# Pacing of the GpSimd row scatters into the slot-ordered DRAM buffers

A Trainium2 kernel in raw Bass, reviewed for correctness before it was run.

## The reference

~~~python
import numpy as np
import jax
import jax.numpy as jnp
def _softmax(x, axis=-1):
    return jax.nn.softmax(x, axis=axis)
def _gelu(x):
    return jax.nn.gelu(x, approximate=True)
def _silu(x):
    return jax.nn.silu(x)
def _sigmoid(x):
    return jax.nn.sigmoid(x)
def _layernorm(x, axis=-1, eps=1e-05):
    m = jnp.mean(x, axis=axis, keepdims=True)
    v = jnp.var(x, axis=axis, keepdims=True)
    return (x - m) / jnp.sqrt(v + eps)
def _scatter_add(tgt, idx, src, axis=0):
    return tgt.at[idx].add(src)
def _segment_sum(src, seg, n):
    return jax.ops.segment_sum(src, seg, n)
kernel_name = 'mk_macaron_d1_jaxref_r8_b676f5'
def setup_inputs(seed: int=0):
    np.random.seed(seed)
    _w = jnp.asarray
    def _L0_attn_setup():
        import jax, jax.numpy as jnp
        import numpy as np
        import math
        B, S, D, H, DH = (4, 256, 128, 8, 64)
        SCALE = 1.0 / math.sqrt(DH)
        EPS = 1e-08
        def _xavier(key, shape, gain):
            std = gain * np.sqrt(2.0 / (shape[0] + shape[1]))
            return (jax.random.normal(key, shape, jnp.float32) * std).astype(jnp.float32)
        def _stable_lse(a, b):
            m = jnp.maximum(a, b)
            return m + jnp.log1p(jnp.exp(-jnp.abs(a - b)))
        key = jax.random.key(seed)
        ks = jax.random.split(key, 7)
        return {'x': jax.random.normal(ks[0], (B, S, D), jnp.float32), 'W_q': _xavier(ks[1], (H * DH, D), 0.1), 'W_k': _xavier(ks[2], (H * DH, D), 0.1), 'W_v': _xavier(ks[3], (D, D), 1.0), 'W_alpha_w': jax.random.normal(ks[4], (H * DH, D), jnp.float32) * 0.01, 'W_alpha_b': jnp.ones((H * DH,), jnp.float32), 'W_o': _xavier(ks[5], (D, D), 0.1)}
    _L0_attn_in = _L0_attn_setup()
    def _L0_ffn_setup():
        import jax, jax.numpy as jnp
        import numpy as np
        LATENT = 128
        LEAF_W = 64
        DEPTH = 4
        N_LEAVES = 2 ** DEPTH
        N_NODES = 2 ** DEPTH - 1
        B, S = (4, 256)
        def _fff_params(key, prefix):
            ks = jax.random.split(key, 4)
            d, h, l, n = (LATENT, LEAF_W, N_LEAVES, N_NODES)
            s_in = 1.0 / np.sqrt(d).astype(np.float32)
            s_h = 1.0 / np.sqrt(h).astype(np.float32)
            return {f'{prefix}_node_w': jax.random.normal(ks[0], (n, d), jnp.float32) * s_in, f'{prefix}_node_b': jax.random.normal(ks[1], (n,), jnp.float32) * s_in, f'{prefix}_w1': jax.random.normal(ks[2], (l, d, h), jnp.float32) * s_in, f'{prefix}_b1': jnp.zeros((l, h), jnp.float32), f'{prefix}_w2': jax.random.normal(ks[3], (l, h, d), jnp.float32) * s_h, f'{prefix}_b2': jnp.zeros((l, d), jnp.float32)}
        def _fff(x, node_w, node_b, w1, b1, w2, b2):
            Bx, Sx, D = x.shape
            xf = x.reshape(-1, D)
            N = xf.shape[0]
            cur = jnp.zeros((N,), jnp.int32)
            for _ in range(DEPTH):
                pw = node_w[cur]
                score = jnp.einsum('nd,nd->n', xf, pw) + node_b[cur]
                cur = 2 * cur + 1 + (score >= 0).astype(jnp.int32)
            leaf = cur - N_NODES
            sel = jax.nn.one_hot(leaf, N_LEAVES, dtype=xf.dtype)
            hidden_all = jax.nn.relu(jnp.einsum('nd,ldh->lnh', xf, w1) + b1[:, None, :])
            hidden = hidden_all * sel.T[:, :, None]
            out = jnp.einsum('lnh,lho->no', hidden, w2) + sel @ b2
            return out.reshape(Bx, Sx, D)
        key = jax.random.key(seed)
        kx, kq, kk, kv = jax.random.split(key, 4)
        inp = {'x': jax.random.normal(kx, (B, S, LATENT), jnp.float32)}
        inp.update(_fff_params(kq, 'q'))
        inp.update(_fff_params(kk, 'k'))
        inp.update(_fff_params(kv, 'v'))
        return inp
    _L0_ffn_in = _L0_ffn_setup()
    _d = {'L0_attn_x': _L0_attn_in['x'], 'L0_attn_W_q': _L0_attn_in['W_q'], 'L0_attn_W_k': _L0_attn_in['W_k'], 'L0_attn_W_v': _L0_attn_in['W_v'], 'L0_attn_W_alpha_w': _L0_attn_in['W_alpha_w'], 'L0_attn_W_alpha_b': _L0_attn_in['W_alpha_b'], 'L0_attn_W_o': _L0_attn_in['W_o'], 'L0_ffn_q_node_w': _L0_ffn_in['q_node_w'], 'L0_ffn_q_node_b': _L0_ffn_in['q_node_b'], 'L0_ffn_q_w1': _L0_ffn_in['q_w1'], 'L0_ffn_q_b1': _L0_ffn_in['q_b1'], 'L0_ffn_q_w2': _L0_ffn_in['q_w2'], 'L0_ffn_q_b2': _L0_ffn_in['q_b2'], 'L0_ffn_k_node_w': _L0_ffn_in['k_node_w'], 'L0_ffn_k_node_b': _L0_ffn_in['k_node_b'], 'L0_ffn_k_w1': _L0_ffn_in['k_w1'], 'L0_ffn_k_b1': _L0_ffn_in['k_b1'], 'L0_ffn_k_w2': _L0_ffn_in['k_w2'], 'L0_ffn_k_b2': _L0_ffn_in['k_b2'], 'L0_ffn_v_node_w': _L0_ffn_in['v_node_w'], 'L0_ffn_v_node_b': _L0_ffn_in['v_node_b'], 'L0_ffn_v_w1': _L0_ffn_in['v_w1'], 'L0_ffn_v_b1': _L0_ffn_in['v_b1'], 'L0_ffn_v_w2': _L0_ffn_in['v_w2'], 'L0_ffn_v_b2': _L0_ffn_in['v_b2']}
    _x0 = _d['L0_attn_x']
    _d['L0_attn_x'] = jax.random.normal(jax.random.fold_in(jax.random.key(seed), 1), (8, 1024, 128), dtype=_x0.dtype)
    del _x0
    return _d
def reference(L0_attn_x, L0_attn_W_q, L0_attn_W_k, L0_attn_W_v, L0_attn_W_alpha_w, L0_attn_W_alpha_b, L0_attn_W_o, L0_ffn_q_node_w, L0_ffn_q_node_b, L0_ffn_q_w1, L0_ffn_q_b1, L0_ffn_q_w2, L0_ffn_q_b2, L0_ffn_k_node_w, L0_ffn_k_node_b, L0_ffn_k_w1, L0_ffn_k_b1, L0_ffn_k_w2, L0_ffn_k_b2, L0_ffn_v_node_w, L0_ffn_v_node_b, L0_ffn_v_w1, L0_ffn_v_b1, L0_ffn_v_w2, L0_ffn_v_b2):
    def _L0_attn_ref(x, W_q, W_k, W_v, W_alpha_w, W_alpha_b, W_o):
        import jax, jax.numpy as jnp
        import numpy as np
        import math
        B, S, D, H, DH = (4, 256, 128, 8, 64)
        SCALE = 1.0 / math.sqrt(DH)
        EPS = 1e-08
        def _xavier(key, shape, gain):
            std = gain * np.sqrt(2.0 / (shape[0] + shape[1]))
            return (jax.random.normal(key, shape, jnp.float32) * std).astype(jnp.float32)
        def _stable_lse(a, b):
            m = jnp.maximum(a, b)
            return m + jnp.log1p(jnp.exp(-jnp.abs(a - b)))
        Bx, Sx, _ = x.shape
        q = (x @ W_q.T).reshape(Bx, Sx, H, DH)
        k = (x @ W_k.T).reshape(Bx, Sx, H, DH)
        v = x @ W_v.T
        b = (q * k).sum(-1) * SCALE
        alpha = (x @ W_alpha_w.T + W_alpha_b).reshape(Bx, Sx, H, DH)
        a = -jax.nn.softplus(alpha).sum(-1)
        vs = jnp.sign(v)
        vs = jnp.where(vs == 0, jnp.ones_like(vs), vs)
        vl = jnp.log(jnp.abs(v) + EPS)
        ln0 = b[:, 0]
        nm0 = b[:, 0, :, None] + vl[:, 0, None, :]
        sg0 = jnp.broadcast_to(vs[:, 0, None, :], nm0.shape)
        y0 = (sg0 * jnp.exp(nm0 - ln0[..., None])).sum(-2)
        def step(carry, inp):
            ln, nm, sg = carry
            a_t, b_t, vl_t, vs_t = inp
            ln = _stable_lse(a_t + ln, b_t)
            dec = a_t[..., None] + nm
            new = b_t[..., None] + vl_t[:, None, :]
            m = jnp.maximum(dec, new)
            ssum = sg * jnp.exp(dec - m) + vs_t[:, None, :] * jnp.exp(new - m)
            nsg = jnp.sign(ssum)
            nsg = jnp.where(nsg == 0, jnp.ones_like(nsg), nsg)
            nm = m + jnp.log(jnp.abs(ssum) + EPS)
            y = (nsg * jnp.exp(nm - ln[..., None])).sum(-2)
            return ((ln, nm, nsg), y)
        xs = (jnp.moveaxis(a[:, 1:], 1, 0), jnp.moveaxis(b[:, 1:], 1, 0), jnp.moveaxis(vl[:, 1:], 1, 0), jnp.moveaxis(vs[:, 1:], 1, 0))
        _, ys = jax.lax.scan(step, (ln0, nm0, sg0), xs)
        y = jnp.concatenate([y0[:, None, :], jnp.moveaxis(ys, 0, 1)], axis=1)
        return y @ W_o.T
    def _L0_ffn_ref(x, q_node_w, q_node_b, q_w1, q_b1, q_w2, q_b2, k_node_w, k_node_b, k_w1, k_b1, k_w2, k_b2, v_node_w, v_node_b, v_w1, v_b1, v_w2, v_b2):
        import jax, jax.numpy as jnp
        import numpy as np
        LATENT = 128
        LEAF_W = 64
        DEPTH = 4
        N_LEAVES = 2 ** DEPTH
        N_NODES = 2 ** DEPTH - 1
        B, S = (4, 256)
        def _fff_params(key, prefix):
            ks = jax.random.split(key, 4)
            d, h, l, n = (LATENT, LEAF_W, N_LEAVES, N_NODES)
            s_in = 1.0 / np.sqrt(d).astype(np.float32)
            s_h = 1.0 / np.sqrt(h).astype(np.float32)
            return {f'{prefix}_node_w': jax.random.normal(ks[0], (n, d), jnp.float32) * s_in, f'{prefix}_node_b': jax.random.normal(ks[1], (n,), jnp.float32) * s_in, f'{prefix}_w1': jax.random.normal(ks[2], (l, d, h), jnp.float32) * s_in, f'{prefix}_b1': jnp.zeros((l, h), jnp.float32), f'{prefix}_w2': jax.random.normal(ks[3], (l, h, d), jnp.float32) * s_h, f'{prefix}_b2': jnp.zeros((l, d), jnp.float32)}
        def _fff(x, node_w, node_b, w1, b1, w2, b2):
            Bx, Sx, D = x.shape
            xf = x.reshape(-1, D)
            N = xf.shape[0]
            cur = jnp.zeros((N,), jnp.int32)
            for _ in range(DEPTH):
                pw = node_w[cur]
                score = jnp.einsum('nd,nd->n', xf, pw) + node_b[cur]
                cur = 2 * cur + 1 + (score >= 0).astype(jnp.int32)
            leaf = cur - N_NODES
            sel = jax.nn.one_hot(leaf, N_LEAVES, dtype=xf.dtype)
            hidden_all = jax.nn.relu(jnp.einsum('nd,ldh->lnh', xf, w1) + b1[:, None, :])
            hidden = hidden_all * sel.T[:, :, None]
            out = jnp.einsum('lnh,lho->no', hidden, w2) + sel @ b2
            return out.reshape(Bx, Sx, D)
        q = _fff(x, q_node_w, q_node_b, q_w1, q_b1, q_w2, q_b2)
        k = _fff(x, k_node_w, k_node_b, k_w1, k_b1, k_w2, k_b2)
        v = _fff(x, v_node_w, v_node_b, v_w1, v_b1, v_w2, v_b2)
        scale = 1.0 / np.sqrt(LATENT).astype(np.float32)
        attn = jax.nn.softmax(jnp.einsum('bqd,bkd->bqk', q, k) * scale, axis=-1)
        return jnp.einsum('bqk,bkd->bqd', attn, v)
    x = L0_attn_x
    x = x + 0.5 * _L0_ffn_ref(_layernorm(x, axis=-1), L0_ffn_q_node_w, L0_ffn_q_node_b, L0_ffn_q_w1, L0_ffn_q_b1, L0_ffn_q_w2, L0_ffn_q_b2, L0_ffn_k_node_w, L0_ffn_k_node_b, L0_ffn_k_w1, L0_ffn_k_b1, L0_ffn_k_w2, L0_ffn_k_b2, L0_ffn_v_node_w, L0_ffn_v_node_b, L0_ffn_v_w1, L0_ffn_v_b1, L0_ffn_v_w2, L0_ffn_v_b2)
    x = x + _L0_attn_ref(_layernorm(x, axis=-1), L0_attn_W_q, L0_attn_W_k, L0_attn_W_v, L0_attn_W_alpha_w, L0_attn_W_alpha_b, L0_attn_W_o)
    x = x + 0.5 * _L0_ffn_ref(_layernorm(x, axis=-1), L0_ffn_q_node_w, L0_ffn_q_node_b, L0_ffn_q_w1, L0_ffn_q_b1, L0_ffn_q_w2, L0_ffn_q_b2, L0_ffn_k_node_w, L0_ffn_k_node_b, L0_ffn_k_w1, L0_ffn_k_b1, L0_ffn_k_w2, L0_ffn_k_b2, L0_ffn_v_node_w, L0_ffn_v_node_b, L0_ffn_v_w1, L0_ffn_v_b1, L0_ffn_v_w2, L0_ffn_v_b2)
    return x
_drawn_inputs = setup_inputs
def setup_inputs(seed=0):
    import zlib
    import numpy as np
    out = dict(_drawn_inputs(seed))
    spreads = {'L0_attn_W_alpha_b': (1.0, 0.6),
     'L0_ffn_q_b1': (0.0, 0.8),
     'L0_ffn_q_b2': (0.0, 0.8),
     'L0_ffn_k_b1': (0.0, 0.8),
     'L0_ffn_k_b2': (0.0, 0.8),
     'L0_ffn_v_b1': (0.0, 0.705),
     'L0_ffn_v_b2': (0.0, 0.388)}
    factors = {'L0_attn_W_q': 173.2,
     'L0_attn_W_k': 64.0,
     'L0_ffn_q_node_w': 7.2,
     'L0_ffn_q_node_b': 8.0,
     'L0_ffn_q_w1': 8.0,
     'L0_ffn_q_w2': 6.968,
     'L0_ffn_k_node_w': 7.017,
     'L0_ffn_k_node_b': 8.0,
     'L0_ffn_k_w1': 8.0,
     'L0_ffn_k_w2': 7.061,
     'L0_ffn_v_node_b': 3.609,
     'L0_attn_W_alpha_w': 8.0}
    for name, (base, spread) in spreads.items():
        noise = np.random.default_rng([zlib.crc32(name.encode()), seed]).standard_normal(out[name].shape)
        drawn = base * np.exp(spread * noise) if base else spread * noise
        out[name] = jnp.asarray(drawn.astype(out[name].dtype))
    for name, factor in factors.items():
        out[name] = (out[name] * factor).astype(out[name].dtype)
    return out
~~~

## The kernel before

This version passed the check below.

Parts that the change does not touch are left out, as marked.

~~~python
from contextlib import ExitStack
import concourse.bass as bass
from concourse import mybir
P = 128
D = 128
S = 1024
NB = 8
GB = 4
NG = NB // GB
TB = S // P
NT = GB * TB
NF = 3
NL = 16
FL = NF * NL
HID = 64
NN = NL - 1
N45 = NF * NN
SLOTS = -(-(NT + NL - 1) // 4) * 4
QUADS = SLOTS // 4
NQ = NF * QUADS
WCOL = 196
H = 8
DH = 64
HD = H * DH
GH = GB * H
RING = 3
LN_EPS = 1e-5
EPS = 1e-8
ATT_SCALE = 1.0 / float(D) ** 0.5
MIX_SCALE = 1.0 / float(DH) ** 0.5
FAR = -1.0e30
ALU = mybir.AluOpType
ACT = mybir.ActivationFunctionType
# ... lines 34 to 37 left out
AX_X = mybir.AxisListType.X
FORDER = (1, 0, 2)
C = 32
CQ = P // C
C_ID = 0
C_THR = C_ID + P
C_RST16 = C_THR + NT
C_SLOT = C_RST16 + FL
C_F16 = C_SLOT + 1
C_TS = C_F16 + NF
C_BLK = C_TS + C
C_ROWS = C_BLK + CQ
C_OWN = C_ROWS + CQ
C_ONE = C_OWN + GH * CQ
C_KEPT = C_ONE + 1
C_NEGL = C_KEPT
C_SEL = C_NEGL + P
C_END = C_SEL + H * P
COST = {
# ... lines 57 to 69 left out
EITHER = ("ACT", "DVE")
SEEN = {"PE": 0.25, "ACT": 0.1, "DVE": 0.1, "POOL": 0.1, "SP": 2.3}
RSUM = 4
RMAX = 3
TURN = 0.22
SPELL = 3.4
LOW, HIGH, GAP = 0.2, 0.7, 0.6
RANK = {"route": (0, 1, 0, 1), "scatter": (0, 1, 2, 3), "leaves": (0, 1, 2, 1), "attention": (0, 1, 2, 2), "project": (0, 1), "recur": (0, 1)}
# ... lines 78 to 410 left out
def build_kernel(nc, io):
    ctx = ExitStack()
    def sb(name, shape, dt):
        return ctx.enter_context(nc.sbuf_tensor(name, shape, dt))
    def sem(name):
        return ctx.enter_context(nc.semaphore(name))
    order, uses, turns = plan()
    pairs = [ctx.enter_context(nc.psum_tensor(f"pair{i}", [P, 2, 512], F32)) for i in range(2)]
    singles = [ctx.enter_context(nc.psum_tensor(f"one{i}", [P, 512], F32)) for i in range(4)]
# ... lines 420 to 432 left out
    xs = {(g, f): nc.dram_tensor(f"xs{g}{f}", [SLOTS * P, D], F32, kind="Internal").ap() for g in range(NG) for f in range(NF)}
    ys = {(g, f): nc.dram_tensor(f"ys{g}{f}", [SLOTS * P, D], F32, kind="Internal").ap() for g in range(NG) for f in range(NF)}
# ... lines 435 to 452 left out
    X = sb("X", [P, NB * TB, D], F32)
    XH = [sb(f"XH{g}", [P, NT, D], F32) for g in range(NG)]
# ... lines 455 to 497 left out
    HW = TB * C
# ... lines 499 to 512 left out
    wd = [nc.dram_tensor(f"wd{m}", [GH, S], F32, kind="Internal").ap() for m in range(NG)]
    s_x = [sem(f"s_x{b}") for b in range(NB)]
    s_const = sem("s_const")
    s_mixw = sem("s_mixw")
    s_zeroed = {(g, f): sem(f"s_zeroed{g}{f}") for g in range(NG) for f in range(NF)}
    s_scat = {(g, f): sem(f"s_scat{g}{f}") for g in range(NG) for f in range(NF)}
    s_xq = [sem(f"s_xq{i}") for i in range(RING)]
    s_wl = [[sem(f"s_wl{i}_{q}") for q in range(4)] for i in range(RING)]
    s_yst = [sem(f"s_yst{i}") for i in range(2)]
    s_raw = [sem(f"s_raw{i}") for i in range(5)]
    s_val = [sem(f"s_val{i}") for i in range(2)]
    s_out = sem("s_out")
    s_wout = sem("s_wout")
    s_win = sem("s_win")
    s_var = sem("s_var")
    s_mvar = sem("s_mvar")
    s_norm = sem("s_norm")
    s_cum = sem("s_cum")
    s_base = sem("s_base")
    s_slot = sem("s_slot")
    s_pos = sem("s_pos")
    s_negmax = sem("s_negmax")
    s_xm = sem("s_xm")
    s_tok = [sem("s_tok_a"), sem("s_tok_b")]
    s_ra = sem("s_ra")
    s_rb = sem("s_rb")
    s_decay = sem("s_decay")
    s_uin = sem("s_uin")
    s_wcz = sem("s_wcz")
    s_zero = sem("s_zero")
    s_wch = sem("s_wch")
    s_wcl = sem("s_wcl")
    s_run = sem("s_run")
    s_last = sem("s_last")
    s_half = sem("s_half")
    s_const_ok = sem("s_const_ok")
    s_memset = sem("s_memset")
    s_mixw_ok = sem("s_mixw_ok")
    s_vec = sem("s_vec")
    s_rstd = sem("s_rstd")
    s_mrstd = sem("s_mrstd")
    s_kh = sem("s_kh")
    s_qh = sem("s_qh")
    s_mth = sem("s_mth")
    s_soft = sem("s_soft")
    s_turned = sem("s_turned")
    s_ea = sem("s_ea")
    s_eb = sem("s_eb")
    s_act = sem("s_act")
    s_pv = sem("s_pv")
    s_len = sem("s_len")
    s_pend = sem("s_pend")
    s_prods = sem("s_prods")
    s_block = sem("s_block")
    n_q = GB * TB
    gathers = fetch_order()
    n_raw = len(gathers)
    fetched = {what: r for r, what in enumerate(gathers)}
    def raw_no(j, f, i):
        return j * n_raw + fetched[f, i]
    def raw_turn(j, r):
        f, i = gathers[r]
        return ("q", j, i) if f == 0 else ("k", j, i // TB, (i % TB) // 4)
    def sync(e):
        w = Waits(e)
        ids = {}
        def load_x(j, k):
            g, (fi, u) = j % 2, divmod(k, QUADS)
            f, kk = FORDER[fi], j * NQ + k
            if k >= RING:
                w.wait_ge(*full("xt", j, k - RING))
            elif j:
                w.wait_ge(*full("xt", j - 1, NQ - RING + k))
            w.wait_ge(s_scat[g, f], 16 * NT * (j // 2 + 1))
            c0 = u * 4 * P
            e.dma_start(xq[kk % RING][:], xs[g, f][c0:c0 + 4 * P].rearrange("(t p) d -> p t d", p=P)).then_inc(s_xq[kk % RING], 16)
        def load_w(j, k):
            g, (fi, u) = j % 2, divmod(k, QUADS)
            f, kk = FORDER[fi], j * NQ + k
            if u % 2 == 0:
                w.wait_ge(*empty("leaf", j, f))
                _, ids[k] = nc.values_load_multi_w_load_instructions(
                    leaf[g][0:1, f, u * 4:u * 4 + 8], engines=[mybir.EngineType.SP], min_val=0, max_val=FL - 1,
                    skip_runtime_bounds_check_because="the table is clamped to its 48 rows where it is made")
            row, q0 = (ids[k - 1], 4) if u % 2 else (ids[k], 0)
            if k >= RING:
                w.wait_ge(*full("y", j, k - RING))
            elif j:
                w.wait_ge(*full("y", j - 1, NQ - RING + k))
            for q in range(4):
                e.dma_start(wl[kk % RING][:, q, :], io["wp"][bass.ds(row[q0 + q], 1)].rearrange("o p c -> p (o c)")).then_inc(s_wl[kk % RING][q], 16)
        def store_y(j, k):
            g, (fi, u) = j % 2, divmod(k, QUADS)
            kk, c0 = j * NQ + k, u * 4 * P
            w.wait_ge(*empty("y", j, k))
            e.dma_start(ys[g, FORDER[fi]][c0:c0 + 4 * P].rearrange("(t p) d -> p t d", p=P), yo[kk % 2][:]).then_inc(s_yst[kk % 2], 16)
        xv = io["x"].rearrange("b (t p) d -> p (b t) d", p=P)
        out = io["out"].rearrange("b (t p) d -> p (b t) d", p=P)
        e.dma_start(cst[:], io["cst"][:, 0:C_KEPT]).then_inc(s_const, 16)
        e.dma_start(staged, io["cst"][:, C_KEPT:C_END]).then_inc(s_const, 16)
        for g in range(NG):
            for b in range(g * GB, (g + 1) * GB):
                e.dma_start(X[:, b * TB:(b + 1) * TB, :], xv[:, b * TB:(b + 1) * TB, :]).then_inc(s_x[b], 16)
                if b == 0:
                    e.dma_start(nodew[:], io["nodew"]).then_inc(s_const, 16)
                    e.dma_start(nodeb[:], io["nodeb"].partition_broadcast(P)).then_inc(s_const, 16)
            w.wait_ge(s_memset, 1)
            for f in FORDER:
                zv = xs[g, f].rearrange("(n p r) d -> n p (r d)", p=P, r=8)
                for n in range(SLOTS // 8):
                    e.dma_start(zv[n], zeros).then_inc(s_zeroed[g, f], 16)
        for step, *a in order["SP"]:
            if step == "w":
                load_w(*a)
            elif step == "x":
                load_x(*a)
            elif step == "y":
                store_y(*a)
            elif step == "mixw":
                v0 = v[0][:].rearrange("p t d -> p (t d)")
                v1 = v[1][:].rearrange("p t d -> p (t d)")
                e.dma_start(wo[:], io["wo"]).then_inc(s_mixw, 16)
                e.dma_start(v1[:, 512:640], io["wv"]).then_inc(s_mixw, 16)
                e.dma_start(v1[0:1, 640:1024], io["alpha_b"][:, 0:384]).then_inc(s_mixw, 16)
                e.dma_start(bias_row, io["alpha_b"][:, 384:512]).then_inc(s_mixw, 16)
                e.dma_start(v0, io["wqka"][:, 0:1024]).then_inc(s_mixw, 16)
                e.dma_start(v1[:, 0:512], io["wqka"][:, 1024:1536]).then_inc(s_mixw, 16)
            elif step == "dout":
                m = a[0]
                w.wait_ge(s_decay, m + 1)
                e.dma_start(wd[m], sa).then_inc(s_wout, 16)
            elif step == "din":
                m = a[0]
                w.wait_ge(s_wout, 16 * (m + 1))
                if m:
                    w.wait_ge(*full("e", m - 1, GB - 1))
                for b in range(GB):
                    for c in range(CQ):
                        p0 = b * 32 + c * H
                        e.dma_start(wc[p0:p0 + H], wd[m][b * H:(b + 1) * H].rearrange("h (i c t) -> c h i t", i=TB, c=CQ)[c]).then_inc(s_win, 16)
            elif step == "out":
                j, b = a
                g = j % 2
                c = slice((g * GB + b) * TB, (g * GB + b + 1) * TB)
                w.wait_ge(*empty("o", j, b * TB + TB - 1))
                e.dma_start(out[:, c, :], X[:, c, :]).then_inc(s_out, 16)
        w.wait_ge(s_out, 16 * NB)
    def gpsimd(e):
        w = Waits(e)
        def fetch(j, rr):
            f, i = gathers[rr]
            g, r = j % 2, raw_no(j, f, i)
            fi = FORDER.index(f)
            if r >= 5:
                w.wait_ge(*full(*raw_turn((r - 5) // n_raw, (r - 5) % n_raw)))
            kk = j * NQ + (fi + 1) * QUADS - 1
            w.wait_ge(s_yst[kk % 2], 16 * (kk // 2 + 1))
            w.wait_ge(s_yst[(kk - 1) % 2], 16 * ((kk - 1) // 2 + 1))
            e.indirect_dma_start(
                raw[r % 5][:], None, ys[g, f],
                bass.IndirectOffsetOnAxis(ap=pos[g][:, f, i:i + 1], axis=0)).then_inc(s_raw[r % 5], 16)
        def fetch_v(j, b, i):
            g, bb = j % 2, j * GB + b
            kk = j * NQ + NQ - 1
            w.wait_ge(s_yst[kk % 2], 16 * (kk // 2 + 1))
            w.wait_ge(s_yst[(kk - 1) % 2], 16 * ((kk - 1) // 2 + 1))
            w.wait_ge(s_mixw_ok, 1)
            if bb >= 2:
                w.wait_ge(*full("o", (bb - 2) // GB, (bb - 2) % GB * TB + TB - 1))
            e.indirect_dma_start(
                v[bb % 2][:, i, :], None, ys[g, 2],
                bass.IndirectOffsetOnAxis(ap=pos[g][:, 2, b * TB + i:b * TB + i + 1], axis=0)).then_inc(s_val[bb % 2], 16)
        def lengths(m, n):
            b, hh = divmod(n, 2)
            if n == 0:
                w.wait_ge(s_wout, 16 * (m + 1))
                w.wait_ge(*empty("ut", m))
            elif n == 1:
                w.wait_ge(*full("ut", m))
            else:
                w.wait_ge(s_half, 2 * GB * m + n - 1)
                w.wait_ge(s_last, 2 * GB * m + n - 1)
            h0 = b * H + hh * 4
            e.tensor_tensor(span[hh].rearrange("p (h i t) -> p h i t", h=4, i=TB),
                            tsmask.unsqueeze(1).unsqueeze(1).to_broadcast([P, 4, TB, C]),
                            enter[:, :, h0:h0 + 4].rearrange("p i h -> p h i").unsqueeze(3).to_broadcast([P, 4, TB, C]),
                            ALU.mult).then_inc(s_len, 1)
        def blocks(m, n):
            if n >= 2:
                w.wait_ge(*full("yb", m, n - 2))
            g4 = gsum[:, n * 4 * C:(n + 1) * 4 * C].rearrange("p (i t) -> p i t", t=C)
            e.tensor_tensor(diagonal[n % 2], g4.unsqueeze(2).to_broadcast([P, 4, CQ, C]),
                            blk.unsqueeze(1).unsqueeze(3).to_broadcast([P, 4, CQ, C]), ALU.mult).then_inc(s_block, 1)
        for step, *a in order["POOL"]:
            if step == "scat":
                j, fi, i0 = a
                g, f = j % 2, FORDER[fi]
                w.wait_ge(s_pos, 3 * j + fi + 1)
                w.wait_ge(s_zeroed[g, f], 16 * (SLOTS // 8))
                for i in range(i0, i0 + 2):
                    e.indirect_dma_start(
                        xs[g, f], bass.IndirectOffsetOnAxis(ap=pos[g][:, f, i:i + 1], axis=0),
                        XH[g][:, i, :], None).then_inc(s_scat[g, f], 16)
            elif step == "fetch":
                fetch(*a)
            elif step == "val":
                fetch_v(*a)
            elif step == "len":
                lengths(*a)
            elif step == "pend":
                m = a[0]
                w.wait_ge(s_half, 2 * GB * (m + 1))
                w.wait_ge(s_last, 2 * GB * (m + 1))
                w.wait_ge(s_run, m + 1)
                e.tensor_tensor(prods_end, own_rows.unsqueeze(2).to_broadcast([P, GH, TB, CQ]),
                                run[:, :, C - 1].unsqueeze(1).unsqueeze(3).to_broadcast([P, GH, TB, CQ]), ALU.mult).then_inc(s_pend, 1)
            elif step == "prods":
                m = a[0]
                w.wait_ge(*full("pb", m, 0))
                w.wait_ge(*full("pb", m, 1))
                e.tensor_tensor(prods, run[:].unsqueeze(2).to_broadcast([P, TB, CQ, C]),
                                rows.unsqueeze(1).unsqueeze(3).to_broadcast([P, TB, CQ, C]), ALU.mult).then_inc(s_prods, 1)
            elif step == "blocks":
                m, n = a
                w.wait_ge(*full("st", m, 0))
                w.wait_ge(*full("st", m, 1))
                blocks(m, n)
    def scalar(e):
        e.preload_act_table_set("natural_log_exp_and_others")
        w = Waits(e)
        own = Own(s_act)
        def flat(t):
            return t[:].rearrange("p a b -> p (a b)")
        def turn_r(j, hb, q):
            u = uses["rx", j, hb, q]
            w.wait_ge(*full("rx", j, hb, q))
            if j and hb == 0:
                w.wait_ge(s_pos, 3 * j)
            e.copy(rxt[q].rearrange("p a b -> p (a b)"), ps(u)).then_inc(s_empty[u.bank], 1)
        def turn_x(j, k):
            kk = j * NQ + k
            w.wait_ge(*full("xt", j, k))
            if k >= 2:
                w.wait_ge(*full("h", j, k - 2))
            elif j:
                w.wait_ge(*full("h", j - 1, NQ - 2 + k))
            e.copy(flat(xt[kk % 2]), ps(uses["xt", j, k])).then_inc(s_empty[uses["xt", j, k].bank], 1)
        def query(j, n):
            nn = j * n_q + n
            w.wait_ge(*full("q", j, n))
            if nn >= 2:
                w.wait_ge(*full("s", (nn - 2) // n_q, (nn - 2) % n_q))
            e.copy(qh[nn % 2][:], ps(uses["q", j, n])[:, 0:P]).then_inc(s_qh, 1)
        def keys(j, b, half):
            bb = j * GB + b
            w.wait_ge(*full("k", j, b, half))
            if bb >= 2:
                w.wait_ge(*full("s", (bb - 2) // GB, (bb - 2) % GB * TB + TB - 1))
            e.copy(kh[bb % 2][:, half * 512:(half + 1) * 512], ps(uses["k", j, b, half])).then_inc(s_kh, 1)
        def expo(j, n):
            nn, u = j * n_q + n, uses["s", j, n]
            w.wait_ge(s_negmax, nn + 1)
            if nn >= 2:
                w.wait_ge(*full("t", (nn - 2) // n_q, (nn - 2) % n_q, 1))
            e.activation(pr[nn % 2][:], pair_ps(u)[:].rearrange("p a b -> p (a b)"), ACT.Exp, bias=st[nn % 4][:, 1:2],
                         scale=ATT_SCALE, accum_out=st[nn % 4][:, 2:3]).then_inc(s_empty[u.bank], 1)
        def sp_free(turn):
            if turn >= 3:
                w.wait_ge(s_tok[turn % 2], (turn - 3) // 2 + 1)
        def roots(rs_t, b, s_in, s_out, turn):
            c = b * TB
            r0, ve = rs_t[:, c:c + TB], rs_t[:, NT + c:NT + c + TB]
            w.wait_ge(s_in, turn)
            e.activation(r0, ve, ACT.Ln).then_inc(*own.next())
            w.wait_ge(own.sem, own.n)
            e.activation(r0, r0, ACT.Exp, scale=-0.5).then_inc(s_out, 1)
        softened = {}
        for step, *a in order["ACT"]:
            if step == "rsq":
                j, b = a
                roots(rstd, b, s_var, s_rstd, j * GB + b + 1)
            elif step == "rturn":
                turn_r(*a)
            elif step == "xt":
                turn_x(*a)
            elif step == "relu":
                j, k = a
                kk, u = j * NQ + k, uses["h", j, k]
                w.wait_ge(*full("h", j, k))
                if k >= 2:
                    w.wait_ge(*full("y", j, k - 2))
                elif j:
                    w.wait_ge(*full("y", j - 1, NQ - 2 + k))
                for q in range(4):
                    i = e.activation(hid[kk % 2][0:HID, q, :], ps(u)[0:HID, q * P:(q + 1) * P], ACT.Relu,
                                     bias=wl[kk % RING][0:HID, q, HID + D:HID + D + 1])
                i.then_inc(s_empty[u.bank], 1)
            elif step == "yo":
                j, k = a
                kk, u = j * NQ + k, uses["y", j, k]
                w.wait_ge(*full("y", j, k))
                if kk >= 2:
                    w.wait_ge(s_yst[kk % 2], 16 * (kk // 2))
                e.mul(flat(yo[kk % 2]), ps(u), 0.5 if FORDER[k // QUADS] == 2 else 1.0).then_inc(s_empty[u.bank], 1)
            elif step == "keys":
                keys(*a)
            elif step == "query":
                query(*a)
            elif step == "expo":
                expo(*a)
            elif step == "pt":
                j, n, half = a
                nn, u = j * n_q + n, uses["t", j, n, half]
                w.wait_ge(*full("t", j, n, half))
                if half == 0 and nn >= 2:
                    w.wait_ge(*full("o", (nn - 2) // n_q, (nn - 2) % n_q))
                elif half == 1 and nn:
                    w.wait_ge(s_pv, nn)
                e.copy(flat(pt[(2 * nn + half) % 3]), ps(u)).then_inc(s_empty[u.bank], 1)
            elif step == "msq":
                m, b = a
                roots(m_rs, b, s_mvar, s_mrstd, m * GB + b + 1)
            elif step == "mth":
                m, h = a
                w.wait_ge(*full("mt", m, h))
                if h or m:
                    w.wait_ge(*full("ma", *((m, h * 4 - 1) if h else (m - 1, NT - 1))))
                e.copy(mt_h[:], ps(uses["mt", m, h])).then_inc(s_mth, 1)
            elif step == "sq":
                m, t = a
                tt, u = m * NT + t, uses["mq", m, t]
                w.wait_ge(*full("mq", m, t))
                sp_free(2 * tt)
                e.mul(sp[2 * tt % 3][:], ps(u), MIX_SCALE).then_inc(s_empty[u.bank], 1)
            elif step == "abs":
                m, t = a
                tt = m * NT + t
                w.wait_ge(*full("ma", m, t))
                sp_free(2 * tt + 1)
                e.activation(sp[(2 * tt + 1) % 3][:], ps(uses["ma", m, t]), ACT.Abs).then_inc(*own.next())
                softened[tt] = own.n
            elif step == "exp":
                m, t = a
                tt = m * NT + t
                s = sp[(2 * tt + 1) % 3]
                w.wait_ge(own.sem, softened[tt])
                e.activation(s[:], s[:], ACT.Exp, scale=-1.0).then_inc(*own.next())
                softened[tt] = own.n
            elif step == "ln":
                m, t = a
                tt = m * NT + t
                s = sp[(2 * tt + 1) % 3]
                w.wait_ge(own.sem, softened[tt])
                e.activation(s[:], s[:], ACT.Ln, bias=1.0).then_inc(s_soft, 1)
            elif step == "zc":
                m, h = a
                u = uses["z", m, h]
                w.wait_ge(*full("z", m, h))
                for f in FORDER:
                    w.wait_ge(s_scat[m, f], 16 * NT)
                e.copy(XH[m][:, h * 4:(h + 1) * 4, :].rearrange("p a b -> p (a b)"), ps(u)).then_inc(s_empty[u.bank], 1)
            elif step == "enter":
                m = a[0]
                u = uses["ut", m]
                w.wait_ge(*full("ut", m))
                if m:
                    w.wait_ge(s_len, 2 * GB * m)
                e.copy(enter[:].rearrange("p i k -> p (i k)"), ps(u)[:, 0:TB * GH]).then_inc(s_empty[u.bank], 1)
            elif step == "wch":
                m = a[0]
                w.wait_ge(s_wcz, m + 1)
                if m:
                    w.wait_ge(*full("wb", m - 1, 2 * GB - 1, 1))
                e.copy(wc_h[:], wc[:].rearrange("p i t -> p (i t)")).then_inc(s_wch, 1)
            elif step == "ends":
                m, b = a
                u = uses["e", m, b]
                w.wait_ge(*full("e", m, b))
                e.copy(ends[:, b * HW:(b + 1) * HW], ps(u)[:, 0:HW]).then_inc(s_empty[u.bank], 1)
            elif step == "turned":
                m = a[0]
                w.wait_ge(s_zero, m + 1)
                w.wait_ge(*empty("pb", m, 0))
                w.wait_ge(*empty("pb", m, 1))
                for b in range(GB):
                    i = e.copy(turned[:, :, b], states[:, b * HW:(b + 1) * HW].rearrange("p (h i c) -> p i c h", h=H, i=TB))
                i.then_inc(s_turned, 1)
            elif step == "before":
                m, q = a
                u = uses["st", m, q]
                w.wait_ge(*full("st", m, q))
                e.copy(before[:, q * 4:(q + 1) * 4, :].rearrange("p i d -> p (i d)"), ps(u)).then_inc(s_empty[u.bank], 1)
            elif step == "ra":
                w.wait_ge(s_ra, a[0] + 1)
                e.activation(sa[:], sa[:], ACT.Exp).then_inc(s_ea, 1)
            elif step == "rb":
                w.wait_ge(s_rb, a[0] + 1)
                e.activation(sbb[:], sbb[:], ACT.Exp).then_inc(s_eb, 1)
    def vector(e):
        w = Waits(e)
        own = Own(s_vec)
# ... lines 914 to 1589 left out
def kernel(**inputs):
# ... lines 1591 to 1615 left out
    for k, v in arrays.items():
        io[k] = nc.dram_tensor(f"in_{k}", v.shape, mybir.dt.from_np(v.dtype), kind="ExternalInput").ap()
    io["out"] = nc.dram_tensor("out_x", (NB, S, D), F32, kind="ExternalOutput").ap()
# ... lines 1619 to 1622 left out
~~~

## The change

The GpSimd queue scatters normalized rows from `XH[g]` into `xs[g, f]`, with 32 indirect DMAs for each group and tree. The change bounds how many are outstanding: from the fourth scatter on, the queue waits until the count on `s_scat[g, f]` stands two DMAs behind the next issue. About three scatters then stay in flight, so the software descriptor queue is not flooded, and consumers still wait for the full total.

~~~diff
--- before.py
+++ after.py
@@ -709,8 +709,10 @@
                 g, f = j % 2, FORDER[fi]
                 w.wait_ge(s_pos, 3 * j + fi + 1)
                 w.wait_ge(s_zeroed[g, f], 16 * (SLOTS // 8))
                 for i in range(i0, i0 + 2):
+                    if i > 2:
+                        w.wait_ge(s_scat[g, f], 16 * (NT * (j // 2) + i - 2))
                     e.indirect_dma_start(
                         xs[g, f], bass.IndirectOffsetOnAxis(ap=pos[g][:, f, i:i + 1], axis=0),
                         XH[g][:, i, :], None).then_inc(s_scat[g, f], 16)
             elif step == "fetch":
~~~

## The check

The check is the build for the chip, then a run in the instruction-level simulator with its race detector on. The run must end, and the outputs must be finite and agree with the reference within bounds. The ways it can end:

A. it passes
B. a data race: two accesses to the same memory (SBUF, PSUM or DRAM) that nothing orders, a PSUM bank conflict among them
C. a semaphore race: a wait that different increments can meet, or an increment or clear that is not ordered with a wait and can change what the wait sees
D. deadlock or hang: instructions wait on each other for ever, whether the build finds the cycle, the simulator stops, or the run times out
E. NaN or inf turns up in an output or on the way
F. wrong values: finite, but they differ from the reference by more than the check allows
G. a read of memory that was never written or still holds another tile's data, or an access out of bounds
H. the build refuses the kernel: no space, an operand or instruction that the hardware rules do not allow, or a check of the builder such as low-precision accumulation
I. the chip stops the program with an error

## The review, before the run

**What the change touches.** One semaphore family, `s_scat[g, f]`, gains a new waiter, which is the GpSimd queue that also issues the DMAs feeding it. No buffer, index, shape or arithmetic changes.

**Counts.** `NT` is 4 * 8 = 32, so one round adds 32 * 16 = 512. In the first round (`j // 2 == 0`), i = 3 waits for 16 with scatters 0, 1 and 2 issued, which can supply 48. At i = 4 it waits for 32 with 64 possible, and at i = 31 for 464 with 496 possible. In the second round the base is 512, so i = 3 waits for 528 with 560 possible. Each target lies 32 below what has been issued, so the wait can always be met.

**Deadlock.** The increments come only from DMAs already issued on the same queue. Those need nothing further from any engine, because the `s_pos` and `s_zeroed` waits precede them. This assumes `plan()`, which is not shown, emits the pairs `i0` in ascending order. The targets rise steadily, so a `Waits` helper that drops waits already covered stays correct.

**Which increments meet the new wait.** This place deserves the least trust. The line is `w.wait_ge(s_scat[g, f], 16 * (NT * (j // 2) + i - 2))`. At i = 3 the target is 16, but three DMAs may be in flight on that one semaphore. The Trainium skill, on DMA bandwidth and descriptors, says a software-generated DMA posts +1 from each of 16 engines as each finishes. It warns that two DMAs in flight on one semaphore make a partial count ambiguous.

The value 16 can therefore be 16 + 0 + 0, or 6 + 5 + 5 with no scatter complete. The same holds at every later i: the target for i - 2 DMAs can be filled partly by DMAs i - 2 and i - 1. No other semaphore separates them.

The wait protects no buffer, so an early release would not corrupt a value. A detector that checks semaphores objects to the ambiguity itself.

**How the rest of the kernel avoids this.** DMAs that may overlap and are awaited separately have separate semaphores: `s_raw[r % 5]`, `s_xq[kk % RING]`, `s_wl[kk % RING][q]`, `s_yst[kk % 2]` and `s_x[b]`. `s_raw` is on this same GpSimd queue. Where many DMAs share one, the visible waits ask for the whole batch: `16 * (SLOTS // 8)` on `s_zeroed`, and `16 * NT * (j // 2 + 1)` on `s_scat` in `load_x`. Before the change every visible `s_scat` wait needed every increment issued so far. The new wait is the first visible partial one.

**The counter-argument.** If the simulator treats DMAs of one GpSimd queue as completing in order, the count is unambiguous and the kernel passes. The skill's ordering section argues against relying on that.

**Checked and found safe.**
- Data order on `xs`: `load_x` still waits for the full total before reading, and the zero fill is still complete before the first scatter.
- Reuse of `XH[m]`: the `zc` step still waits for `16 * NT` on all three trees before it overwrites the tile.
- Rounds: `load_x` consumes the full first total before the second round's chain can reach its scatters, so the base of 512 is settled.
- Descriptor pressure only falls, and no new memory, operand form or uninitialised read appears.
- Numerics are the same as in the version that passed.

**Chances.** A 0.22, B 0.02, C 0.70, D 0.03, E 0.00, F 0.01, G 0.00, H 0.01, I 0.01.

Forecast: C

## The result

The version failed with a semaphore race.

~~~text
SemaphoreRace: Pool (I-12673) waits for semaphore $133 s_scat01 >= 16, which can be met by Pool (I-12664) (incremented it to 16) and also by Pool (I-12670) (incremented it to 48): on hardware the wait may pass after either.
~~~

## The repair

A later version passed the same check. Against the failing version:

~~~diff
--- before.py
+++ after.py
@@ -18,18 +18,19 @@
 SLOTS = -(-(NT + NL - 1) // 4) * 4
 QUADS = SLOTS // 4
 NQ = NF * QUADS
 WCOL = 196
 H = 8
 DH = 64
 HD = H * DH
 GH = GB * H
 RING = 3
+SCATS = 4
 LN_EPS = 1e-5
 EPS = 1e-8
 ATT_SCALE = 1.0 / float(D) ** 0.5
 MIX_SCALE = 1.0 / float(DH) ** 0.5
 FAR = -1.0e30
 ALU = mybir.AluOpType
 ACT = mybir.ActivationFunctionType
 F32 = mybir.dt.float32
 F32R = mybir.dt.float32r
@@ -509,19 +510,19 @@
     turned = room[2][:].rearrange("p (i b c h) -> p i b c h", i=TB, b=GB, c=CQ)
     before = room[1][:, 0:S].rearrange("p (i d) -> p i d", d=D)
     prods = room[0][:].rearrange("p (i c t) -> p i c t", i=TB, c=CQ)
     diagonal = [room[2][:, k * 512:(k + 1) * 512].rearrange("p (i c t) -> p i c t", i=4, c=CQ) for k in range(2)]
     wd = [nc.dram_tensor(f"wd{m}", [GH, S], F32, kind="Internal").ap() for m in range(NG)]
     s_x = [sem(f"s_x{b}") for b in range(NB)]
     s_const = sem("s_const")
     s_mixw = sem("s_mixw")
     s_zeroed = {(g, f): sem(f"s_zeroed{g}{f}") for g in range(NG) for f in range(NF)}
-    s_scat = {(g, f): sem(f"s_scat{g}{f}") for g in range(NG) for f in range(NF)}
+    s_scat = [sem(f"s_scat{i}") for i in range(SCATS)]
     s_xq = [sem(f"s_xq{i}") for i in range(RING)]
     s_wl = [[sem(f"s_wl{i}_{q}") for q in range(4)] for i in range(RING)]
     s_yst = [sem(f"s_yst{i}") for i in range(2)]
     s_raw = [sem(f"s_raw{i}") for i in range(5)]
     s_val = [sem(f"s_val{i}") for i in range(2)]
     s_out = sem("s_out")
     s_wout = sem("s_wout")
     s_win = sem("s_win")
     s_var = sem("s_var")
@@ -562,34 +563,37 @@
     s_pv = sem("s_pv")
     s_len = sem("s_len")
     s_pend = sem("s_pend")
     s_prods = sem("s_prods")
     s_block = sem("s_block")
     n_q = GB * TB
     gathers = fetch_order()
     n_raw = len(gathers)
     fetched = {what: r for r, what in enumerate(gathers)}
+    def scattered(j, fi):
+        return 16 * ((j * NF + fi + 1) * NT // SCATS)
     def raw_no(j, f, i):
         return j * n_raw + fetched[f, i]
     def raw_turn(j, r):
         f, i = gathers[r]
         return ("q", j, i) if f == 0 else ("k", j, i // TB, (i % TB) // 4)
     def sync(e):
         w = Waits(e)
         ids = {}
         def load_x(j, k):
             g, (fi, u) = j % 2, divmod(k, QUADS)
             f, kk = FORDER[fi], j * NQ + k
             if k >= RING:
                 w.wait_ge(*full("xt", j, k - RING))
             elif j:
                 w.wait_ge(*full("xt", j - 1, NQ - RING + k))
-            w.wait_ge(s_scat[g, f], 16 * NT * (j // 2 + 1))
+            for s in s_scat:
+                w.wait_ge(s, scattered(j, fi))
             c0 = u * 4 * P
             e.dma_start(xq[kk % RING][:], xs[g, f][c0:c0 + 4 * P].rearrange("(t p) d -> p t d", p=P)).then_inc(s_xq[kk % RING], 16)
         def load_w(j, k):
             g, (fi, u) = j % 2, divmod(k, QUADS)
             f, kk = FORDER[fi], j * NQ + k
             if u % 2 == 0:
                 w.wait_ge(*empty("leaf", j, f))
                 _, ids[k] = nc.values_load_multi_w_load_instructions(
                     leaf[g][0:1, f, u * 4:u * 4 + 8], engines=[mybir.EngineType.SP], min_val=0, max_val=FL - 1,
@@ -704,23 +708,24 @@
             e.tensor_tensor(diagonal[n % 2], g4.unsqueeze(2).to_broadcast([P, 4, CQ, C]),
                             blk.unsqueeze(1).unsqueeze(3).to_broadcast([P, 4, CQ, C]), ALU.mult).then_inc(s_block, 1)
         for step, *a in order["POOL"]:
             if step == "scat":
                 j, fi, i0 = a
                 g, f = j % 2, FORDER[fi]
                 w.wait_ge(s_pos, 3 * j + fi + 1)
                 w.wait_ge(s_zeroed[g, f], 16 * (SLOTS // 8))
                 for i in range(i0, i0 + 2):
-                    if i > 2:
-                        w.wait_ge(s_scat[g, f], 16 * (NT * (j // 2) + i - 2))
+                    n = (j * NF + fi) * NT + i
+                    if n >= SCATS:
+                        w.wait_ge(s_scat[n % SCATS], 16 * (n // SCATS))
                     e.indirect_dma_start(
                         xs[g, f], bass.IndirectOffsetOnAxis(ap=pos[g][:, f, i:i + 1], axis=0),
-                        XH[g][:, i, :], None).then_inc(s_scat[g, f], 16)
+                        XH[g][:, i, :], None).then_inc(s_scat[n % SCATS], 16)
             elif step == "fetch":
                 fetch(*a)
             elif step == "val":
                 fetch_v(*a)
             elif step == "len":
                 lengths(*a)
             elif step == "pend":
                 m = a[0]
                 w.wait_ge(s_half, 2 * GB * (m + 1))
@@ -864,20 +869,20 @@
                 m, t = a
                 tt = m * NT + t
                 s = sp[(2 * tt + 1) % 3]
                 w.wait_ge(own.sem, softened[tt])
                 e.activation(s[:], s[:], ACT.Ln, bias=1.0).then_inc(s_soft, 1)
             elif step == "zc":
                 m, h = a
                 u = uses["z", m, h]
                 w.wait_ge(*full("z", m, h))
-                for f in FORDER:
-                    w.wait_ge(s_scat[m, f], 16 * NT)
+                for s in s_scat:
+                    w.wait_ge(s, scattered(m, NF - 1))
                 e.copy(XH[m][:, h * 4:(h + 1) * 4, :].rearrange("p a b -> p (a b)"), ps(u)).then_inc(s_empty[u.bank], 1)
             elif step == "enter":
                 m = a[0]
                 u = uses["ut", m]
                 w.wait_ge(*full("ut", m))
                 if m:
                     w.wait_ge(s_len, 2 * GB * m)
                 e.copy(enter[:].rearrange("p i k -> p (i k)"), ps(u)[:, 0:TB * GH]).then_inc(s_empty[u.bank], 1)
             elif step == "wch":
~~~

## Which parts matter

Each of these was run through the same check:

- only the part of the repair at lines 27 to 27 (from `LN_EPS = 1e-5`) of the failing version: failed with a semaphore race, as before

## Why

**The fault.** The added wait is `w.wait_ge(s_scat[g, f], 16 * (NT * (j // 2) + i - 2))`, guarded by `if i > 2:`. It asks for a partial count on a semaphore that several scatters in flight all increment.

The message names `s_scat01`, which is g = 0, f = 1. `FORDER` starts with 1, so this is the first tree of group 0. A target of 16 occurs on that semaphore only when `j // 2` is 0 and i = 3. The wait in the message is therefore the one at i = 3 in the first round.

By then scatters 0, 1 and 2 have been issued on the same Pool queue without any wait on `s_scat` between them. Their increments bring the semaphore to 16, 32 and 48. The tool's two candidates are the instruction that brought it to 16, the first scatter, and the one that brought it to 48, the third. Nothing orders the third scatter's increment after the wait, so reaching 16 does not identify scatter 0.

The later trips have the same form. At i = 4 the target is 32 with 64 issued, and at i = 31 it is 464 with 496 issued. The target always lies 32 below what is outstanding or done. The message names only the first such wait, so the later ones are argued from the code.

**What removes it.** The repair replaces the semaphore per group and tree with four that rotate over all scatters. It numbers them by `n = (j * NF + fi) * NT + i` and waits with `w.wait_ge(s_scat[n % SCATS], 16 * (n // SCATS))`. If `plan()`, which is not shown, issues the scatters in order of n, exactly `n // SCATS` earlier scatters have used that semaphore before scatter n, so the target is the full count issued on it. At n = 4 the wait is for 16 on semaphore 0, where only scatter 0 has incremented. No second scatter is ever in flight on one semaphore.

This cures the fault: each wait now means that the scatter four back has landed. The bound is four in flight, and it also holds across trees, where the failing version started afresh at i = 0.

**The other lines.** `load_x` and `zc` change because `s_scat[g, f]` no longer exists. They wait on all four semaphores for `scattered(j, fi)`, which is 16 * 8 * (j * 3 + fi + 1): 128 after the first tree and 384 after the first group. Such a target may be less than what has been issued on its semaphore, since the next tree's scatters use it too. It stays unambiguous because scatter 32 is issued only after Pool has seen 128 on semaphore 0. These edits keep the data guards and go with the new numbering.

`SCATS = 4` alone was run and failed as before, as expected of a constant that nothing yet uses. The other hunks were not run apart, and the new list would not fit the old `[g, f]` indexing.

**What stays open.** The smaller change is to take the wait out again, which gives the version that passed. If pacing is wanted, the rotation is the tested form. Why the tool names the third scatter and not the second is not settled. Whether pacing gains anything is not shown.

## On a chip

Wrong data is unlikely on a chip: the wait guards no buffer, and `load_x` and `zc` still wait for the full total. The pacing would be unreliable, because the Trainium skill's DMA bandwidth and descriptors page says each of 16 engines posts its own +1 and that DMAs sharing a semaphore can fill one another's count, so 16 need not mean that scatter 0 has landed. This rests on that page and the code; no run on a chip is shown.

## The review in hindsight

The forecast was right, and so was the place. The deciding step was counting issued increments against the target at the first trip: "At i = 3 the target is 16, but three DMAs may be in flight on that one semaphore." The tool reported that wait and that count of 48.

The review also set the new wait beside the kernel's own habits, with rotated semaphores such as `s_raw[r % 5]` on the same queue and whole-batch waits elsewhere. That comparison showed the new line to be the first visible wait on `s_scat` for less than everything issued on it.

It kept one counter-argument open, that DMAs of one GpSimd queue might count as completing in order. The message closes it: the waiter and both incrementers are on Pool, and the tool still refuses. Separating the harmless data order from the ambiguous count kept the forecast away from B and F. No real flaw shows.

## What to carry to other kernels

When a change adds a wait to throttle DMAs, count the increments already issued on that semaphore at the first trip where the wait runs. If the target is less than that total, and nothing orders the increments beyond the target behind those that reach it, more than one DMA can meet it, even when all were issued from one queue and the wait protects no data. Rotate over as many semaphores as DMAs may be in flight, and let each wait ask for everything issued so far on its own semaphore. Then move every other waiter to the new counts and check that later increments are ordered behind them.
